# A change to a kernel

A Trainium2 kernel in Tile for eight cores. Each change is traced through the code before it is run; then its result is given, and at the end why.

## The inputs

From the reference program:

~~~python
kernel_name = 'mk_xattn_seq_d1_seqx_r8_4beb77'
~~~

The reference program's inputs, by name, type and shape, before any split over the cores:

~~~text
x: bfloat16 [16, 64, 128]
ctx_1024: bfloat16 [16, 64, 128]
L0_xattn_sa_wq: bfloat16 [128, 128]
L0_xattn_sa_bq: bfloat16 [128]
L0_xattn_sa_wk: bfloat16 [128, 128]
L0_xattn_sa_bk: bfloat16 [128]
L0_xattn_sa_wv: bfloat16 [128, 128]
L0_xattn_sa_bv: bfloat16 [128]
L0_xattn_sa_wo: bfloat16 [128, 128]
L0_xattn_sa_bo: bfloat16 [128]
L0_xattn_ca_wq: bfloat16 [128, 128]
L0_xattn_ca_bq: bfloat16 [128]
L0_xattn_ca_wk: bfloat16 [128, 128]
L0_xattn_ca_bk: bfloat16 [128]
L0_xattn_ca_wv: bfloat16 [128, 128]
L0_xattn_ca_bv: bfloat16 [128]
L0_xattn_ca_wo: bfloat16 [128, 128]
L0_xattn_ca_bo: bfloat16 [128]
L0_xattn_ln1_g: bfloat16 [128]
L0_xattn_ln1_b: bfloat16 [128]
L0_xattn_ln2_g: bfloat16 [128]
L0_xattn_ln2_b: bfloat16 [128]
L0_xattn_ln3_g: bfloat16 [128]
L0_xattn_ln3_b: bfloat16 [128]
L0_xattn_router_w: bfloat16 [128, 8]
L0_xattn_router_b: bfloat16 [8]
L0_xattn_e_w1: bfloat16 [8, 128, 512]
L0_xattn_e_b1: bfloat16 [8, 512]
L0_xattn_e_w2: bfloat16 [8, 512, 128]
L0_xattn_e_b2: bfloat16 [8, 128]
~~~

## The kernel

This version passes the check below.

~~~python
import contextlib
from concourse import bass, mybir
from concourse.libnrt import TRN2_NUM_CORES_PER_NODE as NODE
from concourse.libnrt import PhysicalAddress, get_dma_mask_from_physical, logical_to_physical_core_id
BF = mybir.dt.bfloat16
F32 = mybir.dt.float32
U32 = mybir.dt.uint32
ALU = mybir.AluOpType
ACTF = mybir.ActivationFunctionType
AX = mybir.AxisListType
ET = mybir.EngineType
CORES = ("core_a", "core_b", "hbm")
NEG = -1.0e30
SCALE = float(8.0**-0.5)
EPS = 1e-5
EPS_HI = 167 * 2.0**-24
def input_shard_spec():
    return {"x": (CORES, None, None), "ctx_1024": (CORES, None, None)}
def kernel(tc, ins, outs):
    nc = tc.nc
    out = outs[0]
    P = {k.removeprefix("L0_xattn_"): v for k, v in ins.items()}
    mm = nc.tensor.matmul
    V, A = nc.vector, nc.scalar
    with contextlib.ExitStack() as st:
        sb = st.enter_context(tc.sbuf_pool(name="sb", bufs=1))
        ps = st.enter_context(tc.psum_pool(name="ps", bufs=1))
        def T(shape, dt, name):
            return sb.tile(shape, dt, name=name, tag=name)
        B = [ps.tile([128, 512], F32, name=f"bank{i}", tag=f"bank{i}") for i in range(8)]
        st.enter_context(tc.manual_schedule(engines={ET.PE, ET.DVE, ET.Activation, ET.SP, ET.Pool}))
        A.preload_act_table_set("natural_log_exp_and_others")
        x_sb = T([128, 128], BF, "x_sb")
        ctx_sb = T([128, 128], BF, "ctx_sb")
        W = {n: T([128, 128], BF, "w_" + n) for n in
             ["sa_wq", "sa_wk", "sa_wv", "sa_wo", "ca_wq", "ca_wk", "ca_wv", "ca_wo"]}
        ROWS = {"sa_bq": ("vq", 0), "sa_bv": ("vv", 0), "sa_bo": ("vc", 0), "ln1_g": ("vc", 1), "ln1_b": ("vc", 2),
                "ca_bo": ("vd", 2), "ca_bq": ("vc", 4), "ca_bv": ("vw", 0), "ln2_g": ("vd", 0), "ln2_b": ("vd", 1),
                "ln3_g": ("ve", 0), "ln3_b": ("ve", 1)}
        VT = {n: T([128, 128], BF, n) for n in ("vq", "vv", "vc", "vw", "vd", "ve")}
        rb = T([128, 8], BF, "rb")
        b2 = T([128, 128], BF, "b2")
        GROUPS = [range(1, 6), range(6, 8)]
        every = [T([32, len(g), 512], BF, f"every{i}") for i, g in enumerate(GROUPS)]
        b1 = T([128, 512], BF, "b1")
        w1 = T([128, 8, 512], BF, "w1")
        w2 = T([128, 8, 4, 128], BF, "w2")
        rw = T([128, 8], BF, "rw")
        junk = T([128, 128], BF, "junk")
        ident = T([128, 128], BF, "ident")
        maskS = T([128, 64], BF, "maskS")
        iota8 = T([128, 8], F32, "iota8")
        nc.gpsimd.memset(ident[:], 1.0)
        V.memset(maskS[:], 0.0)
        nc.gpsimd.affine_select(out=ident[:], in_=ident[:], pattern=[[1, 128]], compare_op=ALU.is_equal, fill=0.0,
                                base=0, channel_multiplier=-1)
        for r in (slice(0, 64), slice(64, 128)):
            nc.gpsimd.affine_select(out=maskS[r, :], in_=maskS[r, :], pattern=[[-1, 64]], compare_op=ALU.is_ge,
                                    fill=NEG, base=0, channel_multiplier=1)
        V.memset(junk[:], 0.0)
        for n in ("vv", "vq", "vc", "vw"):
            V.memset(VT[n][:], 0.0)
        eps = T([128, 1], F32, "eps")
        V.memset(eps[:], EPS)
        ones = T([128, 128], BF, "ones")
        epsr = T([128, 128], BF, "epsr")
        inner = T([128, 4], F32, "inner")
        innerb = T([128, 4], BF, "innerb")
        V.tensor_reduce(out=inner[:], in_=ident[:].rearrange("p (g i e) -> p i g e", g=4, i=4), axis=AX.XY, op=ALU.add)
        V.tensor_copy(out=innerb[:], in_=inner[:])
        half16 = T([128, 16], BF, "half16")
        onesRS = T([128, 64], BF, "onesRS")
        V.memset(half16[:], 0.0)
        V.memset(onesRS[:], 0.0)
        for h2 in range(2):
            V.memset(half16[64 * h2 : 64 * h2 + 64, 8 * h2 : 8 * h2 + 8], 1.0)
            for i2 in range(2):
                c0 = 32 * i2 + 16 * i2 + 8 * h2
                V.memset(onesRS[64 * h2 : 64 * h2 + 64, c0 : c0 + 8], 1.0)
        V.memset(ones[:], 1.0)
        V.memset(epsr[:], 0.0)
        V.memset(epsr[0:1, :], EPS_HI)
        V.memset(epsr[32:33, :], EPS - EPS_HI)
        mean = T([128, 128], BF, "mean")
        V.memset(mean[:], 1.0 / 128)
        nident = T([128, 128], BF, "nident")
        V.tensor_scalar(out=nident[:], in0=ident[:], scalar1=-1.0, scalar2=None, op0=ALU.mult)
        center = T([128, 128], BF, "center")
        V.tensor_tensor(out=center[:], in0=ident[:], in1=mean[:], op=ALU.subtract)
        v4s = T([128, 8, 2, 32], BF, "sa_v4")
        v4c = T([128, 8, 2, 32], BF, "ca_v4")
        combT = T([128, 128], BF, "combT")
        combb = T([128, 128], BF, "combb")
        def row_to_cols(o, name, n, start, stop):
            t, i = ROWS[name]
            mm(o, lhsT=VT[t][:], rhs=ident[:, i : i + 1].broadcast_to([128, n]), start=start, stop=stop,
               skip_group_check=True)
        def row_to_rows(o, name, start, stop):
            t, i = ROWS[name]
            mm(o, lhsT=ident[:, i : i + 1].broadcast_to([128, 128]), rhs=VT[t][:], start=start, stop=stop,
               skip_group_check=True)
        def load_w(name, eng=nc.sync):
            eng.dma_start(out=W[name][:], in_=P[name][:, :])
        def load_v(name, eng=nc.gpsimd):
            t, i = ROWS[name]
            eng.dma_start(out=VT[t][i : i + 1, :], in_=P[name].rearrange("(o d) -> o d", o=1))
        nc.sync.dma_start(out=x_sb[:], in_=P["x"].rearrange("b s d -> (b s) d"))
        load_w("sa_wk")
        load_w("sa_wq")
        load_v("sa_bq", nc.sync)
        nc.sync.dma_start(out=ctx_sb[:], in_=P["ctx_1024"].rearrange("b s d -> (b s) d"))
        load_w("sa_wv")
        load_w("ca_wk")
        load_w("sa_wo")
        load_w("ca_wq")
        load_w("ca_wv")
        load_w("ca_wo")
        nc.sync.dma_start(out=w1[:], in_=P["e_w1"].rearrange("e d f -> d e f"))
        for n in ("sa_bv", "sa_bo", "ln1_g", "ln1_b"):
            load_v(n)
        def warm(bank, n, w=4, c0=0, start=True):
            for _ in range(n):
                mm(bank[:, c0 : c0 + w * 128], lhsT=junk[:], rhs=junk[:, None, :].broadcast_to([128, w, 128]),
                   start=start, stop=True, skip_group_check=True)
        def warm_half(bank, n):
            for _ in range(n):
                mm(bank[0:64, 0:128], lhsT=junk[:, 0:64], rhs=junk[:], start=True, stop=True, skip_group_check=True)
        def halves(ap):
            return ap.rearrange("d (b k) -> d b k", b=2)
        def dup(src, d):
            nc.gpsimd.tensor_copy(out=d[:], in_=halves(src)[:, :, None, :].broadcast_to([128, 2, 2, 64]))
        def kbd_v(t, kbd, n):
            V.tensor_tensor(out=kbd[:, :, 0:n, :],
                            in0=halves(t[:, 0:128])[:, :, None, :].broadcast_to([128, 2, n, 64]),
                            in1=innerb[:, None, 0:n, None].broadcast_to([128, 2, n, 64]), op=ALU.mult)
        def kbd_a(t, kbd, i):
            A.activation(kbd[:, :, i, :], halves(t[:, 0:128]), ACTF.Copy, scale=inner[:, i : i + 1])
        def v_mm(t, dup, w, b, bbs=range(2)):
            for bb in bbs:
                o = t[:, bb * 128 : bb * 128 + 128]
                mm(o, lhsT=dup[:, bb, :, :].rearrange("d t k -> d (t k)"), rhs=W[w][:], start=(bb == 0), stop=False,
                   skip_group_check=True)
                row_to_rows(o, b, False, bb == 1)
        def v_evac(t, v4):
            src = t[:, 0:256].rearrange("p (bg i c) -> p bg i c", bg=8, i=2)
            for i2 in range(2):
                V.tensor_tensor(out=v4[:, :, i2, i2 * 16 : i2 * 16 + 16], in0=src[:, :, i2, :],
                                in1=half16[:, None, :].broadcast_to([128, 8, 16]), op=ALU.mult)
        def causal(BG, ST):
            for c0 in (0, 256):
                for g in range(4):
                    r = slice(64 * (g % 2), 64 * (g % 2) + 64)
                    for hf in range(2):
                        a, b = (ident[r, r], maskS[r, :]) if c0 == 0 else (maskS[r, :], ident[r, r])
                        t = (ST if c0 else BG)[g]
                        mm(t[64 * hf : 64 * hf + 64, c0 : c0 + 256], lhsT=a,
                           rhs=b[:, None, :].broadcast_to([64, 4, 64]), start=(c0 == 0 or g == 0), stop=False,
                           tile_position=(64 * (g % 2), 64 * hf), skip_group_check=True)
        def scores(BG, qT, kbd, first=()):
            for g in range(4):
                r = slice(32 * g, 32 * g + 32)
                for bb in range(2):
                    mm(BG[g][64 * bb : 64 * bb + 64, 0:256], lhsT=qT[r, 64 * bb : 64 * bb + 64],
                       rhs=kbd[r, bb, :, :].rearrange("d i k -> d (i k)"), start=(g in first), stop=True,
                       tile_position=(32 * g, 64 * bb), skip_group_check=True)
        def scores_t(ST, qT, kbd, first=()):
            for i2 in range(2):
                for bb in range(2):
                    for g in range(4):
                        r = slice(32 * g, 32 * g + 32)
                        c0 = 256 + 128 * i2 + 64 * bb
                        mm(ST[g][:, c0 : c0 + 64], lhsT=kbd[r, bb, 2 * i2 : 2 * i2 + 2, :].rearrange("d i k -> d (i k)"),
                           rhs=qT[r, 64 * bb : 64 * bb + 64], start=(g in first and i2 + bb == 0), stop=False,
                           tile_position=(32 * g, 0), skip_group_check=True)
        def softmax_max(BG, m, g):
            V.tensor_reduce(out=m[:, 4 * g : 4 * g + 4], in_=BG[g][:, 0:256].rearrange("p (i k) -> p i k", i=4),
                            axis=AX.X, op=ALU.max)
        def softmax_exp(ST, m, pT, g):
            for i2 in range(2):
                for h2 in range(2):
                    h = 4 * g + 2 * i2 + h2
                    c0 = 256 + 128 * i2
                    mm(ST[g][64 * h2 : 64 * h2 + 64, c0 : c0 + 128], lhsT=m[:, h : h + 1].broadcast_to([128, 64]),
                       rhs=nident[:], start=False, stop=True, skip_group_check=True)
            A.activation(pT[:, g, :, :].rearrange("p i n -> p (i n)"), ST[g][:, 256:512], ACTF.Exp, scale=SCALE)
        def pv_r(R, pT, g):
            q = slice(32 * g, 32 * g + 32)
            for i2 in range(2):
                mm(R[q, 0:128], lhsT=onesRS[:, i2 * 32 : i2 * 32 + 32], rhs=pT[:, g, i2, :],
                   start=(i2 == 0), stop=(i2 == 1), tile_position=(0, 32 * g))
        def pv_o(O, pT, v4, g):
            q = slice(32 * g, 32 * g + 32)
            for bb in range(2):
                for i2 in range(2):
                    mm(O[q, bb * 64 : bb * 64 + 64], lhsT=v4[:, bb * 4 + g, i2, :],
                       rhs=pT[:, g, i2, bb * 64 : bb * 64 + 64], start=(i2 == 0 and bb == 0),
                       stop=(i2 == 1 and bb == 1), tile_position=(0, 32 * g), skip_group_check=True)
        def normalise(O, R, pfx):
            lr = T([128, 128], F32, pfx + "lr")
            rr = T([128, 128], F32, pfx + "rr")
            oT = T([128, 128], BF, pfx + "oT")
            A.activation(lr[:], R[:, 0:128], ACTF.Ln)
            A.activation(rr[:], lr[:], ACTF.Exp, scale=-1.0)
            V.tensor_tensor(out=oT[:], in0=O[:, 0:128], in1=rr[:], op=ALU.mult)
            return oT
        def out_mean(w, pfx):
            s = T([128, 1], F32, pfx + "s")
            u = T([128, 128], BF, pfx + "u")
            A.activation(u[:], w[:], ACTF.Copy, scale=-1.0 / 128, accum_out=s[:])
            return s
        def center_w(w, s, pfx):
            c = T([128, 128], BF, pfx + "c")
            A.activation(c[:], w[:], ACTF.Identity, bias=s[:])
            return c
        def rstd(y, vr, pfx, between):
            sq = T([128, 128], BF, pfx + "sq")
            lg = T([128, 128], F32, pfx + "lg")
            rs = T([128, 128], F32, pfx + "rs")
            A.activation(sq[:], y, ACTF.Square)
            mm(vr[:, 0:128], lhsT=ones[:], rhs=epsr[:], start=True, stop=False)
            between()
            mm(vr[:, 0:128], lhsT=mean[:], rhs=sq[:], start=False, stop=True)
            A.activation(lg[:], vr[:, 0:128], ACTF.Ln)
            A.activation(rs[:], lg[:], ACTF.Exp, scale=-0.5)
            return rs
        BG = B[0:4]
        ST = [B[5], *B[1:4]]
        warm(B[4], 1)
        causal(BG, ST)
        warm(B[4], 1, 2)
        xT = T([128, 128], BF, "xT")
        xTd = T([128, 2, 2, 64], BF, "xTd")
        mm(B[4][:, 0:128], lhsT=x_sb[:], rhs=ident[:], start=True, stop=True)
        V.tensor_copy(out=xT[:], in_=B[4][:, 0:128])
        warm(B[7], 1)
        dup(xT[:], xTd)
        for n in ("ca_bq", "ca_bv"):
            load_v(n)
        for kp in (B[5], B[6]):
            mm(kp[:, 0:128], lhsT=W["sa_wk"][:], rhs=xT[:], start=(kp is B[6]), stop=True, skip_group_check=True)
        mm(B[7][:, 0:128], lhsT=W["sa_wq"][:], rhs=xT[:], start=True, stop=False, skip_group_check=True)
        row_to_cols(B[7][:, 0:128], "sa_bq", 128, False, True)
        warm(B[4], 1)
        kbd = T([128, 2, 4, 64], BF, "sa_kbd")
        kbd_v(B[5], kbd, 3)
        kbd_a(B[6], kbd, 3)
        qT = T([128, 128], BF, "sa_qT")
        A.copy(out=qT[:], in_=B[7][:, 0:128])
        V.memset(v4s[:], 0.0)
        for t in (VT["vd"], VT["ve"], rb):
            V.memset(t[:], 0.0)
        scores(BG, qT, kbd)
        m = T([128, 16], BF, "sa_m")
        pT = T([128, 4, 2, 128], BF, "sa_pT")
        softmax_max(BG, m, 0)
        scores_t(ST, qT, kbd)
        for g in range(1, 4):
            softmax_max(BG, m, g)
        v_mm(B[4], xTd, "sa_wv", "sa_bv")
        mm(B[6][:, 0:128], lhsT=ctx_sb[:], rhs=ident[:], start=True, stop=True)
        swo_mean = out_mean(W["sa_wo"], "swo")
        softmax_exp(ST, m, pT, 0)
        softmax_exp(ST, m, pT, 1)
        cT = T([128, 128], BF, "cT")
        cTd = T([128, 2, 2, 64], BF, "cTd")
        V.tensor_copy(out=cT[:], in_=B[6][:, 0:128])
        softmax_exp(ST, m, pT, 2)
        v_evac(B[4], v4s)
        softmax_exp(ST, m, pT, 3)
        swoc = center_w(W["sa_wo"], swo_mean, "swo")
        dup(cT[:], cTd)
        for n in ("ln2_g", "ln2_b", "ca_bo"):
            load_v(n)
        nc.gpsimd.memset(b1[:], 0.0)
        nc.gpsimd.dma_start(out=b1[0:8, :], in_=P["e_b1"][:, :])
        nc.gpsimd.dma_start(out=rw[:], in_=P["router_w"][:, :])
        nc.gpsimd.dma_start(out=rb[0:1, :], in_=P["router_b"].rearrange("(o d) -> o d", o=1))
        for n in ("ln3_g", "ln3_b"):
            load_v(n)
        nc.gpsimd.memset(b2[:], 0.0)
        nc.gpsimd.dma_start(out=b2[0:8, :], in_=P["e_b2"][:, :])
        nc.gpsimd.memset(w2[0:1, 0, 0, 0:1], 0.0)
        nc.sync.dma_start(out=w2[:], in_=P["e_w2"].rearrange("e (p c) d -> p e c d", c=4))
        nc.gpsimd.memset(combb[:], 0.0)
        for t in every:
            nc.gpsimd.memset(t[:], 0.0)
        nc.gpsimd.iota(iota8[:], pattern=[[1, 8]], base=0, channel_multiplier=0, allow_small_or_imprecise_dtypes=True)
        mm(B[6][:, 128:256], lhsT=W["ca_wk"][:], rhs=cT[:], start=True, stop=True)
        mm(B[0][:, 0:8], lhsT=VT["vc"][:], rhs=ident[:, 0:8], start=True, stop=False, skip_group_check=True)
        for g in range(3):
            pv_r(B[5], pT, g)
        pv_o(B[7], pT, v4s, 0)
        pv_o(B[7], pT, v4s, 1)
        pv_r(B[5], pT, 3)
        pv_o(B[7], pT, v4s, 2)
        pv_o(B[7], pT, v4s, 3)
        cols = T([128, 8], F32, "cols")
        V.tensor_copy(out=cols[:], in_=B[0][:, 0:8])
        SBO, G1, B1 = (cols[:, i : i + 1] for i in range(3))
        colb = T([128, 1], BF, "colb")
        V.tensor_copy(out=colb[:], in_=B1)
        rT = T([128, 128], BF, "rT")
        V.tensor_scalar(out=rT[:], in0=xT[:], scalar1=SBO, scalar2=None, op0=ALU.add)
        ckbd = T([128, 2, 4, 64], BF, "ca_kbd")
        kbd_v(B[6][:, 128:256], ckbd, 4)
        y = B[4]
        mm(B[0][:, 8:9], lhsT=W["ca_wq"][:], rhs=colb[:], start=False, stop=True, skip_group_check=True)
        mm(y[:, 0:128], lhsT=center[:], rhs=rT[:], start=True, stop=False)
        bqc = T([128, 1], BF, "bqc")
        V.tensor_tensor(out=bqc[:], in0=B[0][:, 8:9], in1=cols[:, 4:5], op=ALU.add)
        wqg = T([128, 128], BF, "wqg")
        V.tensor_scalar(out=wqg[:], in0=W["ca_wq"][:], scalar1=G1, scalar2=None, op0=ALU.mult)
        warm(B[1], 1)
        CST = [B[6], *B[1:4]]
        scores_t(CST, bqc[:].broadcast_to([128, 128]), ckbd, range(4))
        oT = normalise(B[7], B[5], "sa_")
        warm(B[5], 1, 1)
        mm(y[:, 0:128], lhsT=swoc[:], rhs=oT[:], start=False, stop=True)
        def prescore():
            scores(BG, bqc[:].broadcast_to([128, 128]), ckbd, (0,))
            mm(B[5][:, 128:256], lhsT=junk[:], rhs=junk[:], start=False, stop=False, skip_group_check=True)
        rs = rstd(y[:, 0:128], B[5], "n1", prescore)
        ycb = T([128, 128], BF, "ycb")
        V.tensor_copy(out=ycb[:], in_=y[:, 0:128])
        V.memset(v4c[:], 0.0)
        mm(B[7][:, 0:128], lhsT=wqg[:], rhs=ycb[:], start=True, stop=True)
        warm(B[7], 1, 2, 256, False)
        v_mm(B[5], cTd, "ca_wv", "ca_bv")
        cqT = T([128, 128], BF, "ca_qT")
        V.tensor_tensor(out=cqT[:], in0=B[7][:, 0:128], in1=rs[:], op=ALU.mult)
        v_evac(B[5], v4c)
        scores(BG, cqT, ckbd)
        m = T([128, 16], BF, "ca_m")
        pT = T([128, 4, 2, 128], BF, "ca_pT")
        softmax_max(BG, m, 0)
        scores_t(CST, cqT, ckbd)
        mm(B[7][:, 256:260], lhsT=VT["vd"][:], rhs=ident[:, 0:4], start=True, stop=True, skip_group_check=True)
        warm(B[5], 1, 3)
        for g in range(1, 4):
            softmax_max(BG, m, g)
        cwoc = center_w(W["ca_wo"], out_mean(W["ca_wo"], "cwo"), "cwo")
        for g in range(4):
            softmax_exp(CST, m, pT, g)
            if g < 3:
                warm_half(B[5], 2)
        cols2 = T([128, 4], F32, "cols2")
        V.tensor_copy(out=cols2[:], in_=B[7][:, 256:260])
        G2, B2, CBO = (cols2[:, i : i + 1] for i in range(3))
        colb2 = T([128, 1], BF, "colb2")
        V.tensor_copy(out=colb2[:], in_=B2)
        xg = T([128, 128], F32, "xg")
        V.scalar_tensor_tensor(out=xg[:], in0=y[:, 0:128], scalar=G1, in1=rs[:], op0=ALU.mult, op1=ALU.mult)
        rT = T([128, 128], BF, "crT")
        V.tensor_scalar(out=rT[:], in0=xg[:], scalar1=CBO, scalar2=B1, op0=ALU.add, op1=ALU.add)
        O, R = B[6], B[5]
        for g in range(4):
            pv_r(R, pT, g)
            pv_o(O, pT, v4c, g)
        for i, n in enumerate(("ln3_g", "ln3_b")):
            row_to_rows(B[4][:, i * 128 : i * 128 + 128], n, i == 0, i == 1)
        H = [B[0], B[1], B[2], B[3], B[5], B[6], B[0], B[4]]
        def h_bias(e, chunks=range(4)):
            for c in chunks:
                o = H[e][:, c * 128 : c * 128 + 128]
                mm(o, lhsT=b1[:, c:512:4], rhs=ident[:, e : e + 1].broadcast_to([128, 128]), start=(c == 0),
                   stop=False, skip_group_check=True)
                if e < 1:
                    mm(o, lhsT=w1[:, e, c:512:4], rhs=colb2[:].broadcast_to([128, 128]), start=False, stop=False,
                       skip_group_check=True)
        y = B[7]
        mm(y[:, 0:128], lhsT=center[:], rhs=rT[:], start=True, stop=False)
        h_bias(0)
        oT = normalise(O, R, "ca_")
        lnb = T([128, 256], F32, "lnb")
        V.tensor_copy(out=lnb[:], in_=B[4][:, 0:256])
        mm(y[:, 0:128], lhsT=cwoc[:], rhs=oT[:], start=False, stop=True)
        def biases():
            h_bias(1, range(3))
        rs = rstd(y[:, 0:128], B[5], "n2", biases)
        A.preload_act_table(ACTF.Gelu)
        rt = B[4]
        mm(rt[:, 0:8], lhsT=colb2[:].broadcast_to([128, 128]), rhs=rw[:], start=True, stop=False, skip_group_check=True)
        mm(rt[:, 0:8], lhsT=ident[:, 0:1].broadcast_to([128, 128]), rhs=rb[:], start=False, stop=False,
           skip_group_check=True)
        h_bias(1, range(3, 4))
        h_bias(2)
        h_bias(3)
        h_bias(4)
        h_bias(5)
        x2T = T([128, 128], BF, "x2T")
        V.scalar_tensor_tensor(out=x2T[:].rearrange("d (t q) -> d q t", t=4),
                               in0=y[:, 0:128].rearrange("d (q t) -> d q t", t=4), scalar=G2,
                               in1=rs[:].rearrange("d (q t) -> d q t", t=4), op0=ALU.mult, op1=ALU.mult)
        mm(rt[:, 0:8], lhsT=x2T[:], rhs=rw[:], start=False, stop=True, skip_group_check=True)
        x2Tb = T([128, 128], BF, "x2Tb")
        V.tensor_scalar(out=x2Tb[:], in0=x2T[:], scalar1=B2, scalar2=None, op0=ALU.add)
        hT = T([128, 8, 4, 128], BF, "hT")
        def h_mm(e):
            for c in range(4):
                mm(H[e][:, c * 128 : c * 128 + 128], lhsT=w1[:, e, c:512:4], rhs=(x2T if e < 1 else x2Tb)[:], start=False, stop=(c == 3),
                   skip_group_check=True)
        def gelu(e, cs=range(4)):
            c0, c1 = cs[0], cs[-1] + 1
            A.activation(hT[:, e, c0:c1, :].rearrange("p c t -> p (c t)"), H[e][:, 128 * c0 : 128 * c1], ACTF.Gelu)
        E = [B[4], B[7], B[2], B[1], B[7], B[5], B[6], B[0]]
        def eo_mm(e):
            for c in range(4):
                mm(E[e][:, 0:128], lhsT=hT[:, e, c, :], rhs=w2[:, e, c, :], start=(c == 0), stop=(c == 3))
        mx = T([128, 8], F32, "mx")
        ix = T([128, 8], U32, "ix")
        ixf = T([128, 8], F32, "ixf")
        df = T([128, 8], F32, "df")
        th = T([128, 8], F32, "th")
        rec = T([128, 8], F32, "rec")
        sm = T([128, 4], F32, "sm")
        th2 = T([128, 1], F32, "th2")
        oh = T([128, 2, 8], F32, "oh")
        mp = T([128, 2, 8], F32, "mp")
        comb = T([128, 8], F32, "comb")
        x2 = T([128, 128], F32, "x2")
        acc = [T([128, 128], F32, f"acc{i}") for i in range(3)]
        def accumulate(e, a, b):
            src, c = E[e][:, 0:128], comb[:, e : e + 1]
            if b is None:
                V.tensor_scalar(out=a[:], in0=src, scalar1=c, scalar2=None, op0=ALU.mult)
            else:
                V.scalar_tensor_tensor(out=a[:], in0=src, scalar=c, in1=b[:], op0=ALU.mult, op1=ALU.add)
        def onehot(j):
            V.tensor_scalar(out=oh[:, j, :], in0=iota8[:], scalar1=ixf[:, j : j + 1], scalar2=0.5, op0=ALU.is_equal,
                            op1=ALU.mult)
        V.max(out=mx[:], in_=rt[:, 0:8])
        V.tensor_scalar(out=df[:], in0=mx[:], scalar1=-1.0, scalar2=mx[:, 0:1], op0=ALU.mult, op1=ALU.add)
        V.max_index(out=ix[:], in_max=mx[:], in_values=rt[:, 0:8])
        V.tensor_copy(out=ixf[:], in_=ix[:])
        A.activation(th[:], df[:], ACTF.Tanh, scale=0.5)
        h_mm(0)
        h_mm(1)
        h_mm(2)
        h_mm(3)
        h_mm(4)
        x2p = B[7]
        mm(x2p[:, 0:128], lhsT=x2Tb[:], rhs=ident[:], start=True, stop=True)
        gelu(0)
        gelu(1)
        gelu(2)
        V.tensor_scalar(out=rec[:], in0=th[:], scalar1=1.0, scalar2=None, op0=ALU.add)
        onehot(0)
        V.reciprocal(out=rec[:], in_=rec[:])
        onehot(1)
        V.tensor_reduce(out=sm[:, 0:1], in_=rec[:], axis=AX.X, op=ALU.add)
        V.tensor_scalar(out=sm[:, 1:2], in0=rec[:, 1:2], scalar1=-1.0, scalar2=1.0, op0=ALU.mult, op1=ALU.add)
        V.tensor_tensor(out=mp[:, 0, :], in0=oh[:, 0, :], in1=oh[:, 1, :], op=ALU.add)
        V.tensor_scalar(out=sm[:, 2:3], in0=sm[:, 0:1], scalar1=2.0, scalar2=-8.0, op0=ALU.mult, op1=ALU.add)
        V.tensor_tensor(out=mp[:, 1, :], in0=oh[:, 0, :], in1=oh[:, 1, :], op=ALU.subtract)
        V.reciprocal(out=sm[:, 3:4], in_=sm[:, 2:3])
        V.tensor_tensor(out=sm[:, 0:1], in0=sm[:, 1:2], in1=sm[:, 3:4], op=ALU.mult)
        V.tensor_copy(out=x2[:], in_=x2p[:, 0:128])
        A.activation(th2[:], sm[:, 0:1], ACTF.Tanh)
        V.scalar_tensor_tensor(out=comb[:], in0=mp[:, 1, :], scalar=th2[:], in1=mp[:, 0, :], op0=ALU.mult, op1=ALU.add)
        V.tensor_copy(out=combb[:, 0:8], in_=comb[:])
        eo_mm(0)
        h_mm(5)
        gelu(3)
        accumulate(0, acc[0], x2)
        h_bias(6)
        h_mm(6)
        gelu(4)
        eo_mm(1)
        accumulate(1, acc[1], None)
        eo_mm(2)
        bp = B[3]
        mm(bp[:, 128:256], lhsT=combb[:], rhs=ident[:], start=True, stop=True, skip_group_check=True)
        V.tensor_copy(out=combT[:], in_=bp[:, 128:256])
        accumulate(2, acc[0], acc[0])
        gelu(5)
        eo_mm(3)
        accumulate(3, acc[1], acc[1])
        h_bias(7)
        h_mm(7)
        mm(bp[:, 256:384], lhsT=combT[:], rhs=b2[:], start=True, stop=True, skip_group_check=True)
        V.tensor_tensor(out=acc[0][:], in0=bp[:, 256:384], in1=acc[0][:], op=ALU.add)
        gelu(6)
        gelu(7, range(2))
        gelu(7, range(2, 4))
        A.preload_act_table_set("natural_log_exp_and_others")
        for e in range(4, 8):
            eo_mm(e)
            accumulate(e, acc[1 - e % 2], acc[1 - e % 2])
        V.tensor_tensor(out=acc[2][:], in0=acc[0][:], in1=acc[1][:], op=ALU.add)
        a = acc[2]
        bs = T([128, 6], F32, "bs")
        ba = T([128, 2], F32, "ba")
        V.bn_stats(out=bs[:], in_=a[:])
        V.bn_aggr(out=ba[:], in_=bs[:])
        l3 = T([128, 1], F32, "l3")
        r3 = T([128, 1], F32, "r3")
        A.activation(l3[:], ba[:, 1:2], ACTF.Ln, bias=eps[:])
        A.activation(r3[:], l3[:], ACTF.Exp, scale=-0.5)
        yg = T([128, 128], F32, "yg")
        V.scalar_tensor_tensor(out=yg[:], in0=a[:], scalar=ba[:, 0:1], in1=lnb[:, 0:128], op0=ALU.subtract,
                               op1=ALU.mult)
        mine = T([128, 128], BF, "mine")
        V.scalar_tensor_tensor(out=mine[:], in0=yg[:], scalar=r3[:], in1=lnb[:, 128:256], op0=ALU.mult, op1=ALU.add)
        with tc.collective(replica_groups=[list(range(8))], shared_outs=[t[:] for t in every], sems=2) as cc:
            for arm in tc.SwitchCoreId([ET.Pool], n=4 * NODE):
                rank = arm.logical % 8
                first = (arm.logical - rank) % NODE
                phys = [logical_to_physical_core_id(first + r, arm.node_id_4 & 1, trn_type="TRN2") for r in range(8)]
                assert phys[rank] == arm.pa.phys
                to = PhysicalAddress.from_phys(phys[0])
                legal = [get_dma_mask_from_physical(p, phys[0]) for p in phys]
                if rank == 0:
                    cc.wait_entry_barrier(synchronizes=[t[:] for t in every])
                    for t, g, recv in zip(every, GROUPS, cc.sems):
                        cc.wait_inc(recv, sum(legal[r].bit_count() for r in g), acquire=[t[:]])
                    continue
                t, g, recv = next(i for i in zip(every, GROUPS, cc.sems) if rank in i[1])
                engines = [i for i in range(16) if legal[rank] >> i & 1]
                cc.remote_dma_fused([
                    bass.RemoteDMATransfer(
                        dma_engine_mask=sum(1 << i for i in engines[j::4]),
                        srcs=[mine[32 * j : 32 * j + 32, :]],
                        dsts=[bass.Dst(t[:, rank - g[0], 128 * j : 128 * j + 128], rid=to.rid, pnc=to.pnc,
                                       write_sem=recv.sem)],
                    ) for j in range(4)
                ])
        rows = out[:, :, :].rearrange("b s d -> (b s) d")
        nc.sync.dma_start(out=rows[0:128, :].rearrange("(q t) d -> t q d", t=4), in_=mine[:])
        for t, g in zip(every, GROUPS):
            nc.sync.dma_start(out=rows[128 * g[0] : 128 * g[-1] + 128, :].rearrange("(r p t) d -> p r (t d)", r=len(g), t=4),
                              in_=t[:])
~~~

## The check

Each version is built for the chip and then run in the instruction-level simulator with its race detector on. The run must end, and the outputs must be finite and agree with the reference within bounds. A version can fail by a data race, a semaphore race, a deadlock, NaN or inf, wrong values, a read of memory that it has not written, or a refusal by the build. The simulator fills memory that was never written with NaN and refuses most reads of bytes that still belong to an earlier tile. Tile gives a tile its slot at its first write; tiles of one tag take their slots in the order in which the code first writes them, while other ready work may be reordered; a deadlock over slots is found when the kernel is built.

## Change 1, to the kernel above

~~~diff
--- before.py
+++ after.py
@@ -60,8 +60,6 @@
         V.memset(junk[:], 0.0)
         for n in ("vv", "vq", "vc", "vw"):
             V.memset(VT[n][:], 0.0)
-        eps = T([128, 1], F32, "eps")
-        V.memset(eps[:], EPS)
         ones = T([128, 128], BF, "ones")
         epsr = T([128, 128], BF, "epsr")
         inner = T([128, 4], F32, "inner")
@@ -482,7 +480,6 @@
         gelu(6)
         gelu(7, range(2))
         gelu(7, range(2, 4))
-        A.preload_act_table_set("natural_log_exp_and_others")
         for e in range(4, 8):
             eo_mm(e)
             accumulate(e, acc[1 - e % 2], acc[1 - e % 2])
@@ -492,10 +489,8 @@
         ba = T([128, 2], F32, "ba")
         V.bn_stats(out=bs[:], in_=a[:])
         V.bn_aggr(out=ba[:], in_=bs[:])
-        l3 = T([128, 1], F32, "l3")
         r3 = T([128, 1], F32, "r3")
-        A.activation(l3[:], ba[:, 1:2], ACTF.Ln, bias=eps[:])
-        A.activation(r3[:], l3[:], ACTF.Exp, scale=-0.5)
+        nc.gpsimd.tensor_scalar(out=r3[:], in0=ba[:, 1:2], scalar1=EPS, scalar2=-0.5, op0=ALU.add, op1=ALU.pow)
         yg = T([128, 128], F32, "yg")
         V.scalar_tensor_tensor(out=yg[:], in0=a[:], scalar=ba[:, 0:1], in1=lnb[:, 0:128], op0=ALU.subtract,
                                op1=ALU.mult)
~~~

### Trace

1. The diff, hunk by hunk.
 - Hunk 1 removes the tile `eps` ([128,1] F32, tag `eps`) and its `V.memset(eps[:], EPS)`.
 - Hunk 2 removes `A.preload_act_table_set("natural_log_exp_and_others")`, which stood after `gelu(7, range(2, 4))`.
 - Hunk 3 removes `l3` and the two ScalarE activations (Ln with bias, Exp with scale -0.5). It adds one `nc.gpsimd.tensor_scalar` that reads `ba[:, 1:2]` and writes `r3`, with add then pow. No PSUM bank, explicit semaphore or loop index changes.

2. Does any other line read a removed name? `eps[:]` was read only by the removed `A.activation(l3[:], ba[:, 1:2], ACTF.Ln, bias=eps[:])`. The other epsilon operand is `epsr`, a separate tile, still written by `V.memset(epsr[:], 0.0)` and the two row memsets. `EPS` stays a module constant and is still used in `EPS - EPS_HI`. `l3` was read only by the removed Exp. No dangling name remains.

3. Does removing the table preload leave a later ScalarE call with the wrong set? After `gelu(7, range(2, 4))` the printed ScalarE calls were only Ln and Exp, both removed. The closing lines use V, Pool and sync. No ACTIVATE follows, so Gelu's set may stay resident. The earlier preloads, at the top and before Gelu, are untouched.

4. Arithmetic of the new line. The old result was exp(-0.5·ln(var+EPS)) = (var+EPS)^-0.5. The new one is (var add 1e-5) pow -0.5, the same quantity. The base is at least 1e-5 while variance is non-negative, so the largest result is about 316 and no NaN arises. `bn_aggr` puts mean in column 0 and variance in column 1, as `scalar=ba[:, 0:1]` with `op0=ALU.subtract` and the old `ba[:, 1:2]` agree.

5. Operand legality on Pool. `ba` and `r3` are F32 tiles from `sb`, in SBUF, so the ban on GpSimd touching PSUM is not met. Both operands are [128,1], start at partition 0, and their 4-byte offsets (4 for `ba[:, 1:2]`) are aligned. Both scalars are fp32 immediates. Is `pow` accepted there? The Trainium skill does not say which ALU operations Pool's tensor_scalar takes. It describes Pool as running software kernels over its cores, which is no bar to pow; ScalarE tables are not involved. This point stays a residual build risk.

6. Ordering into Pool. `V.bn_aggr(out=ba[:], in_=bs[:])` writes on VectorE, and the new instruction reads on Pool. The `manual_schedule` call lists `ET.Pool` among its engines, which fixes issue order for the listed queues; access dependencies still produce waits, as already happens between `V.tensor_copy(out=xT[:], ...)` and Pool's `dup(xT[:], xTd)`. That pair has the same direction and the same kind of tiles. The read after write on `ba` is tracked.

7. Ordering out of Pool. `r3` is read by `V.scalar_tensor_tensor(out=mine[:], ..., scalar=r3[:], ...)`. Pool to VectorE dependencies exist earlier, from the ident `affine_select` to `V.tensor_reduce(out=inner[:], in_=ident[:]...)`. The `yg` instruction in between reads `ba`, `a` and `lnb` only, so it may overlap the Pool instruction: two reads of `ba`, no conflict. `r3` is a fresh bufs=1 tag, with no earlier owner.

8. Pool queue position. Before the new line in code order Pool has `nc.gpsimd.iota(iota8[:], ...)`, long issued. After it come the `SwitchCoreId([ET.Pool], ...)` arms. Can the queue deadlock? The new instruction waits for `ba`, which depends on the expert chain on PE, ACT and DVE. Those need Pool work that stands earlier in the queue (`iota`, memsets, bias loads). The collective on sending ranks needs `mine`, so it had to follow this chain already. On rank 0 the entry-barrier wait comes after the new line too, so `r3` is produced before any Pool wait for peers. No cycle forms.

9. Cross-core reads inside Pool: the skill's GPSIMD page warns that a Pool instruction reading partitions written by another Q7 core in the preceding one needs a wait. The new instruction reads `ba`, written by VectorE, and each core handles its own 16 partitions. The remote transfer sends `mine`, written by VectorE, and does not read `r3`. The warning is not met.

10. Waits between engines leaving with the removed lines: ACT's wait on `ba` and DVE's wait on ACT for `r3`. Did the latter protect anything else? The last ScalarE outputs, `hT` slices, reach PE through `eo_mm(7)`, whose result feeds `accumulate(7, ...)`; that chain carries its own data edges. Bank reads by gelu are followed by no reuse after the removed region, except `E[7] = B[0]` against `H[6] = B[0]`: `gelu(6)` reads B[0], and `eo_mm(7)` writes it later, an edge unrelated to `l3`.

11. Weighing. No race, stale read or cycle was found. The riskiest access is `r3` crossing from Pool to VectorE, closed by the tracked dependence at `scalar=r3[:]`. The leftover doubt is the build's acceptance of pow on Pool. The forecast is a pass.

Verdict before the run: it passes the check (chance of passing: 85 in 100).

### Result

The version was refused by the build.

~~~text
AssertionError: tensor_scalar on nc.gpsimd: op0=add and op1=pow must each be one of bypass, add, subtract, mult, max, min, is_equal, is_gt, is_ge, is_le, is_lt, the Pool engine's TENSOR_SCALAR op set (neuron-cc: NCC_IXCG966 "Instruction engine check failed (Pool)"; a bit-vector op pair is a Vector-engine-only form there, NCC_IBIR766). not_equal and the bit-vector ops run on nc.vector.tensor_scalar; divide, pow, mod and abs_max on neither engine's tensor_scalar
~~~

## Trying a fix

The message refuses `tensor_scalar` on `nc.gpsimd` with `op0=add` and `op1=pow`. Its list for Pool holds add but not pow, and its last clause bars pow from the `tensor_scalar` of VectorE too. The added `nc.gpsimd.tensor_scalar(out=r3[:], ...)` is the only printed line with pow, so no other place needs mending; step 5 had left this point only as a risk. Changing the engine alone cannot cure it. The repair tried here forms 1/sqrt(var + EPS) without pow and without the removed Ln, Exp and table preload. VectorE already runs `V.reciprocal` and `V.tensor_scalar` with mult and add. Averaging s with v/s converges to sqrt(v) from any positive s, and one last reciprocal gives `r3`. VectorE is chosen because those forms are already used there.

~~~diff
--- before.py
+++ after.py
@@ -490,6 +490,14 @@
         V.bn_stats(out=bs[:], in_=a[:])
         V.bn_aggr(out=ba[:], in_=bs[:])
+        v3 = T([128, 1], F32, "v3")
+        q3 = T([128, 1], F32, "q3")
         r3 = T([128, 1], F32, "r3")
-        nc.gpsimd.tensor_scalar(out=r3[:], in0=ba[:, 1:2], scalar1=EPS, scalar2=-0.5, op0=ALU.add, op1=ALU.pow)
+        V.tensor_scalar(out=v3[:], in0=ba[:, 1:2], scalar1=EPS, scalar2=None, op0=ALU.add)
+        V.tensor_scalar(out=r3[:], in0=v3[:], scalar1=0.5, scalar2=0.5, op0=ALU.mult, op1=ALU.add)
+        for _ in range(10):
+            V.reciprocal(out=q3[:], in_=r3[:])
+            V.tensor_scalar(out=q3[:], in0=q3[:], scalar1=v3[:], scalar2=r3[:], op0=ALU.mult, op1=ALU.add)
+            V.tensor_scalar(out=r3[:], in0=q3[:], scalar1=0.5, scalar2=None, op0=ALU.mult)
+        V.reciprocal(out=r3[:], in_=r3[:])
         yg = T([128, 128], F32, "yg")
         V.scalar_tensor_tensor(out=yg[:], in0=a[:], scalar=ba[:, 0:1], in1=lnb[:, 0:128], op0=ALU.subtract,
~~~

Only mult, add and reciprocal remain, all in forms that VectorE already runs here. The start 0.5·v + 0.5 is the first averaging step from 1, and ten more follow. For v between 1e-5 and 1e5 the relative error ends near 5e-6. `v3` and `q3` take the space that `eps` and `l3` left. Every value stays positive, and no output overwrites a pointer scalar. The small remaining risks are a variance far outside that range and the tracking of the repeated writes. Chance of passing: 93 in 100.

The patched version passed the check.

The run confirms that the build takes the patched lines and that the values stay within bounds; it was not run on a chip, and the error near 5e-6 was not measured separately. The patch cures the fault. It gives up Pool for `r3` and its overlap with `yg`. "all in forms that VectorE already runs here" is too wide: no earlier `V.tensor_scalar` pairs mult and add with two pointer scalars.

## Why change 1 failed

The deciding rule comes from the message: Pool's tensor_scalar takes both of its operations from a fixed set, and power is outside it, as it is for the same form on VectorE. The rule concerns the opcode, engine and form, not shapes, memory or ordering. Before the change, the power was formed by the Ln and Exp activations on ScalarE, so no tensor_scalar had to supply it.

On a chip. The build refuses this version, so no program exists and nothing reaches a chip.

The trace in hindsight. Step 5 went wrong. It asked "Is `pow` accepted there?" and answered that software kernels over the cores are "no bar to pow". How Pool executes an instruction says nothing about which opcodes the instruction check admits; that acceptance was assumed, and kept only as a residual risk. In the kernel before the change every `tensor_scalar` is on V, with mult, add and is_equal only, and pow stands nowhere, so no passing line vouched for the pair. Someone who knows the set in the message could decide the case from the added line.

Step 10 says bank reads by gelu are followed by no reuse after the removed region "except" B[0]. The E list also gives `eo_mm(5)` B[5] and `eo_mm(6)` B[6]; B[5] and B[6] are `H[4]` and `H[5]`, read by `gelu(4)` and `gelu(5)`. The miss has no bearing on the refusal.

To carry over. When a change moves arithmetic into a Pool `tensor_scalar`, check both `op0` and `op1` against the set the builder admits for that engine and instruction form; pow is outside it, on VectorE's tensor_scalar too.
